# A change to a kernel

A Trainium2 kernel in raw Bass. Each change is traced through the code before it is run; then its result is given, and at the end why.

## The inputs

From the reference program:

~~~python
kernel_name = 'mk_macaron_d1_jaxref_r8_7b21a2'
_drawn_inputs = setup_inputs
def setup_inputs(seed: int=0):
    np.random.seed(seed)
    _w = jnp.asarray
    def _L0_attn_setup():
        import jax, jax.numpy as jnp
        import numpy as np
        HIDDEN = 256
        N_HEADS = 16
        N_KV_HEADS = 4
        HEAD_DIM = 128
        THETA = 10000.0
        MASK_NEG = -2.3819763e+38
        def apply_rotary_emb(x, theta=THETA):
            B, S, H, D = x.shape
            half = D // 2
            freqs = 1.0 / theta ** (jnp.arange(0, D, 2, dtype=jnp.float32) / D)
            ang = jnp.arange(S, dtype=jnp.float32)[:, None] * freqs[None, :]
            cos = jnp.cos(ang)[None, :, None, :]
            sin = jnp.sin(ang)[None, :, None, :]
            xf = x.astype(jnp.float32)
            x1, x2 = (xf[..., :half], xf[..., half:])
            real = x1 * cos - x2 * sin
            imag = x1 * sin + x2 * cos
            return jnp.concatenate([real, imag], axis=-1).astype(x.dtype)
        key = jax.random.key(seed)
        k1, k2, k3 = jax.random.split(key, 3)
        B, S = (2, 256)
        lim_qkv = 1.0 / np.sqrt(HIDDEN)
        lim_o = 1.0 / np.sqrt(N_HEADS * HEAD_DIM)
        x = jax.random.normal(k1, (B, S, HIDDEN), dtype=jnp.float32)
        Wqkv = jax.random.uniform(k2, (HIDDEN, (N_HEADS + 2 * N_KV_HEADS) * HEAD_DIM), minval=-lim_qkv, maxval=lim_qkv, dtype=jnp.float32)
        Wo = jax.random.uniform(k3, (N_HEADS * HEAD_DIM, HIDDEN), minval=-lim_o, maxval=lim_o, dtype=jnp.float32)
        return {'x': x, 'Wqkv': Wqkv, 'Wo': Wo}
    _L0_attn_in = _L0_attn_setup()
    def _L0_ffn_setup():
        import jax, jax.numpy as jnp
        import numpy as np
        B, T, D, F, E, K = (2, 128, 256, 96, 16, 2)
        key = jax.random.key(seed)
        k0, k1, k2, k3, k4 = jax.random.split(key, 5)
        scale = 0.02
        return {'x': jax.random.normal(k0, (B, T, D), dtype=jnp.float32), 'router_w': jax.random.normal(k1, (D, E), dtype=jnp.float32) * scale, 'gate_w': jax.random.normal(k2, (E, D, F), dtype=jnp.float32) * scale, 'up_w': jax.random.normal(k3, (E, D, F), dtype=jnp.float32) * scale, 'down_w': jax.random.normal(k4, (E, F, D), dtype=jnp.float32) * scale}
    _L0_ffn_in = _L0_ffn_setup()
    _d = {'L0_attn_x': _L0_attn_in['x'], 'L0_attn_Wqkv': _L0_attn_in['Wqkv'], 'L0_attn_Wo': _L0_attn_in['Wo'], 'L0_ffn_router_w': _L0_ffn_in['router_w'], 'L0_ffn_gate_w': _L0_ffn_in['gate_w'], 'L0_ffn_up_w': _L0_ffn_in['up_w'], 'L0_ffn_down_w': _L0_ffn_in['down_w']}
    _x0 = _d['L0_attn_x']
    _d['L0_attn_x'] = jax.random.normal(jax.random.fold_in(jax.random.key(seed), 1), (4, 512, 256), dtype=_x0.dtype)
    del _x0
    return _d
def setup_inputs(seed=0):
    import zlib
    import numpy as np
    out = dict(_drawn_inputs(seed))
    spreads = {}
    factors = {'L0_ffn_router_w': 8.0,
     'L0_ffn_gate_w': 7.789,
     'L0_ffn_up_w': 7.719,
     'L0_ffn_down_w': 7.69}
    for name, (base, spread) in spreads.items():
        noise = np.random.default_rng([zlib.crc32(name.encode()), seed]).standard_normal(out[name].shape)
        drawn = base * np.exp(spread * noise) if base else spread * noise
        out[name] = jnp.asarray(drawn.astype(out[name].dtype))
    for name, factor in factors.items():
        out[name] = (out[name] * factor).astype(out[name].dtype)
    return out
~~~

## The kernel

This version passes the check below. Parts that the changes do not touch are left out, as marked.

~~~python
from contextlib import ExitStack
import concourse.bass as bass
import numpy as np
from concourse import mybir
F32 = mybir.dt.float32
F32R = mybir.dt.float32r
BF16 = mybir.dt.bfloat16
I32 = mybir.dt.int32
ALU = mybir.AluOpType
ACT = mybir.ActivationFunctionType
AX_X = mybir.AxisListType.X
P = 128
# ... lines 13 to 23 left out
class Sizes:
    def __init__(self, x, wqkv, wo, router, gate):
        self.B, self.S, self.D = x
        self.E, _, self.F = gate
        self.T = self.S // P
        self.K = self.D // P
        self.H = wo[0] // P
        self.KV = (wqkv[1] // P - self.H) // 2
        self.G = self.H // self.KV
        self.N = self.B * self.T
        self.GU = 2 * self.K * self.F
        self.UQ = self.KV * 3
        self.UO = self.H // 2
        self.UA = self.UQ + self.UO
# ... lines 38 to 40 left out
def program(nc, A, z, ctx):
    B, S, D, E, F, T, K, G, KV, N = z.B, z.S, z.D, z.E, z.F, z.T, z.K, z.G, z.KV, z.N
    pools = []
    for n, b0, b1 in ((0, 0, 1), (0, 1, B), (1, 0, B - 1), (1, B - 1, B)):
        before = pools[-1] if pools else None
# ... lines 46 to 49 left out
    def sb(name, shape, dt, at=ctx):
# ... lines 51 to 56 left out
    def routing(at, name):
        nt = MT if name == "C" else N
        return {
            "L": sb("L" + name, [P, MT * E], F32, at),
            "cf": sb("cf" + name, [P, K * E + E + 1], F32, at),
            "stats": sb("fstats" + name, [P, nt, 6], F32, at),
# ... lines 63 to 87 left out
    xf = sb("xf", [P, K, S], F32)
# ... lines 89 to 98 left out
    stats = sb("stats", [P, T, 6], F32)
# ... lines 100 to 102 left out
    with ExitStack() as own:
        xT = sb("xT", [P, 2, K * P], F32, own)
# ... lines 105 to 108 left out
    prob1 = sb("prob1", [P, G, S], F32)
    prob0 = sb("prob0", [P, G, S - P], F32)
    prob = [prob0, prob1]
    ropeB = sb("ropeB", [P, 2, S], F32)
    cos = sb("cos", [P, S], F32)
    sin = sb("sin", [P, S], F32)
# ... lines 115 to 128 left out
    w_lo = sem("w_lo")
# ... lines 130 to 169 left out
    acc_in = [sem(f"acc_in{t}") for t in range(N)]
# ... lines 171 to 173 left out
    ax_hi = sem("ax_hi")
    ax_lo = sem("ax_lo")
# ... lines 176 to 201 left out
    def tiles_before(k, b=0):
        g, i = divmod(k, T)
# ... lines 204 to 209 left out
    KCOL, VCOL, VALUES = G, G + 1, G + 2
    LAST_GROUP = UB - T
    LN_GROUP = KV - 2
    ORDER = {
        "pe": """
        S,0,0 S,0,1 T,-1,0 V,-2,2 W,-3,1 T,-1,1 J,0,4 S,0,2 V,-1,0 T,-1,2 S,0,3 V,-1,1 W,-2,0 T,-1,3 S,1,0 S,1,1
        V,-1,2 J,0,0 W,-2,1 V,-1,3 T,0,0 S,1,2 S,1,3 S,2,0 J,0,1 W,-1,0 V,0,0 T,1,0 S,2,1 S,2,2 W,-1,1 J,0,2
        T,1,1 S,2,3 V,1,0 W,0,0 S,3,0 J,0,3 W,0,1 T,2,0 V,1,1 S,3,1 J,0,5 T,2,1 S,3,2 V,2,0 J,0,6 S,3,3 T,2,2
# ... lines 218 to 233 left out
    ORDER_LAST = {
        "pe": """
        S,0,0 S,0,1 T,-1,0 V,-2,2 W,-3,1 T,-1,1 S,0,2 T,-1,2 S,0,3 V,-1,0 W,-2,0 V,-1,1 T,-1,3 S,1,0 V,-1,2 W,-2,1
        T,0,0 S,1,1 V,-1,3 T,0,1 S,1,2 V,0,0 W,-1,0 T,0,2 S,1,3 V,0,1 W,-1,1 S,2,0 V,0,2 T,1,0 S,2,1 T,1,1 S,2,2
        V,1,0 W,0,0 T,1,2 S,2,3 V,1,1 W,0,1 T,1,3 S,3,0 V,1,2 S,3,1 T,2,0 V,1,3 S,3,2 T,2,1 S,3,3 V,2,0 W,1,0
# ... lines 239 to 254 left out
    def group_order(engine, g, table=None, first=False):
        out, due = [], carried.get((engine, g - 1), [])
        for item in (table or ORDER)[engine].split():
# ... lines 258 to 263 left out
            if g == LN_GROUP and what in ("J", "Ja", "Jd") and n == VALUES:
                due = [(after, (what, k, -1 - kk)) for kk, after in enumerate(AX_AFTER[what])]
# ... lines 266 to 269 left out
    AX_AFTER = {"J": (3, 7), "Ja": (2, 5), "Jd": (2, 6)}
# ... lines 271 to 273 left out
    order = [(k, n) for g in range(KV) for w, k, n in group_order("pe", g) if w == "J"]
    JN = len(order)
    JB = JN, (G + 1) * KV, JN - KV
    FIRST = [KCOL, *range(G), VCOL, VALUES]
    def task_count(k, col):
        more, k = divmod(k, UB)
        n = order.index((k, col))
# ... lines 281 to 283 left out
    def first_counts(r):
        return [r, min(r, G + 1), min(r, G + 1)]
    def counts_of(b, k, col, counts):
        return counts or [JB[i] * b + v for i, v in enumerate(task_count(k, col))]
# ... lines 288 to 299 left out
    def rope_slot(col):
        return FIRST.index(col) % 2
# ... lines 302 to 322 left out
    def xh_at(kk):
        return wF[:, XH + kk]
    def xl_at(kk):
        return wF[:, XH + K + kk]
    def qkv_w(g, col, k, part):
        at = (col % 2) * D + k * P
        return wA[:, 2 * (3 * g + col // 2) + part, at:at + P]
    def wo_w(g, h, part):
        hq = G * g + h
        at = (hq % 2) * D
        return wA[:, 2 * (z.UQ + hq // 2) + part, at:at + D]
# ... lines 334 to 351 left out
        flat, at = (wF_flat, 24 * 512 + q.t0 * RW) if q.n == 0 else (wA_flat, 24 * 512)
# ... lines 353 to 377 left out
    def falling(q):
        return ROUTE[q.p]["cf"][:, K * E:(K + 1) * E]
    def slot_index(q):
        return ROUTE[q.p]["cf"][:, (K + 1) * E:(K + 1) * E + 1]
    def upper(q):
        return ROUTE[q.p]["cb"][:, 0:P]
    def ones(q):
        return ROUTE[q.p]["cb"][:, P:2 * P]
    def resets(q):
        at = 2 * P if q.nt == MT else 2 * P + MT * E
        return ROUTE[q.p]["cb"][:, at:at + q.nt * E]
    def lx(q, h):
        return lxC[:, 0] if q.p == 2 else wF_raw[:, 34 + (q.halves + h) % 2]
    XBANKS, GUBANKS, HBANK, YBANK, LXBANKS, A0BANKS = (0, 1), (3, 4), 2, 6, (7, 6), (JBANK, OBANK)
    LOGBANKS = (2, 5, None, 5)
    def rank_bank(q):
        return third_bank(RANKS) if q.p == 2 else LOGBANKS[q.p]
    def lx_bank(q, h):
        return LXBANKS[(q.halves + h) % 2] if q.n == 0 else third_bank(h) if q.p == 2 else JBANK
    def logits_at(q, h, halves=1):
        if q.p == 2:
            return ps[:, third_bank(h), 0:2 * E]
        bank = GUBANKS[1] if q.p == 1 and h < FIRST_HALVES else LOGBANKS[q.p]
        return ps[:, bank, 2 * h * E:2 * (h + halves) * E]
    def ranks_at(q):
        return ps[:, rank_bank(q), MT * E:MT * E + q.nt * E]
    def counts_at(q):
        return ps[:, rank_bank(q), 2 * MT * E:2 * MT * E + E]
    def copies(q, h):
        return (1, 2 + (h >= FIRST_HALVES), 4 + h, 4 + pools[2].nh)[q.p]
    def x_at(s):
        return ps[:, XBANKS[s % 2], 0:K * P]
    def gu_ps(s):
        return ps[:, GUBANKS[s % 2]]
    def h_at(s):
        return ps[0:F, HBANK, 0:P]
    def y_at(s):
        return ps[:, YBANK, 0:D]
    def unit(u):
# ... lines 417 to 423 stand in the diff
    def spread(items, extra, start=0.0, end=1.0):
        items = list(items)
        L = len(items)
        at = [int(L * (start + (end - start) * j / max(len(extra), 1))) for j in range(len(extra))]
        for j, (a, e) in enumerate(zip(at, extra)):
            items.insert(a + j, e)
        return items
    SPLIT_LATE = {"act": (0.3, 0.6), "dve": (0.5, 0.8)}
    GATHERS = {(0, 1): range(12, 16), (0, 3): range(16, 20), (0, 4): range(20, 24), (1, 2): range(24, 28),
               (1, 4): range(28, 32)}
    def turn_of(engine, b):
        out = []
        for g in range(1, KV + 1):
            items = group_order(engine, g, first=b == 0)
            if b == 0 and g == 2 and engine == "pool":
                items = spread(items, [("power", 0, 3)], 0.35, 0.4)
            elif b > 0 and g == 1 and engine == "pool":
                items = items + [("power", 0, (4, 6)[b - 1])]
            if g == 3 and b > 0 and engine == "pool":
                items = spread(items, [("power", 0, (5, 7)[b - 1])], 0.65, 0.7)
            if g == 3 and b > 0 and engine == "dve":
                items = spread(spread(items, [("early", b - 1, n) for n in range(4)], 0.05, 0.55),
                               [("early", b - 1, n) for n in (4, 5)], 0.85, 0.9)
            if (b, g) in GATHERS and engine == "pool":
                items = spread(items, [("gather", 0, j) for j in GATHERS[b, g]], 0.0, 0.5 if g == 1 else 1.0)
            if (b, g) == (0, 1) and engine in ("act", "dve"):
                items = spread(items, [("weights", 0, u) for u in range(LATE, z.UA)], *SPLIT_LATE[engine])
            if b == B - 2 and g == KV:
                items = third_pool(engine, g - KV, items)
                if engine == "pool":
                    items = spread(items, [("power", 0, 2 * B)], 0.8, 0.85)
            out += items
        return out
    SECOND = 3
    EARLY_ROWS = 8
# ... lines 459 to 465 left out
    AFTER = {
        "pe": {0: {"T,0,0": 0, "S,2,0": 1, "T,1,0": 2, "W,-1,1": 3, "T,1,1": 4, "W,0,0": 5, "T,2,0": 6, "V,1,1": 7},
               1: {"T,-1,3": 8, "V,-1,2": 9, "T,0,0": 10, "S,2,0": 11}, 2: {"T,-1,1": 12}},
# ... lines 469 to 481 left out
        return (B - 1) * PB + tiles_before(g * T + i) + j
    def third_pool(engine, g, items):
        due = [(int(len(items) * (start + (end - start) * j / len(steps))), n)
               for start, end, steps in SHARES[engine].get(g, []) for j, n in enumerate(steps)]
        out, after = [], AFTER[engine].get(g, {})
        for at, (what, k, n) in enumerate(items):
            out += [("third", 0, step) for place, step in due if place == at]
            out.append((what, k, n))
            step = after.get(f"{what},{k - (g or KV) * T},{n}")
            if step is not None:
                out.append(("third", 0, step))
        return out + [("third", 0, step) for place, step in due if place >= len(items)]
    def tail_of(engine):
        out = []
        for g in range(1, KV):
            items = [i for i in group_order(engine, g, ORDER_LAST if g == KV - 1 else None)
                     if not (i[0] in ("J", "Ja", "Jd") and i[2] < 0) and i[0] != "ln"]
            out += third_pool(engine, g, items)
        return out
    def steps(n):
        first, second = pools[2 * n:2 * n + 2]
        for i in range(-2, first.ns + second.ns + 2):
            q, at = (first, i) if i < first.ns else (second, i - first.ns)
            yield q, at, first.tiles + i
    def has_tile(n, at):
        return pools[2 * n].tiles <= at < pools[2 * n + 1].end
    def pool_of(at):
        return next(q for q in pools if at < q.end)
    def yo(s):
        at = 36 * 512 + (s % RING) * D
        return wA_flat[:, at:at + D]
    def loaded(s):
        return 16 * (s // XR + 1)
    def stored(s):
        return 16 * (s // RING + 1)
# ... lines 517 to 527 stand in the diff
            return divmod(j, 2)
        b, r = divmod(j, 2 * T)
        k, t = divmod(r, T)
        return b * T + t, k
    def gathers_of(q):
        return range(2 * q.t0, 2 * (q.t0 + q.nt))
    def accumulated(k):
        return 16 * (k + 1)
    ADD_FROM = 7
    def gathered(j):
        return wF_flat[:, (j % GR) * D:(j % GR + 1) * D]
    NORMS = [O["rs"][:, :, pools[p].t0:pools[p].t0 + pools[p].nt] for p in (0, 1)] + [rs[:]] * (2 * B - 2)
    NORMS += [C["rs"][:, :, 0:T], O["rs"][:, :, 0:T]]
    NORMS = list(enumerate(NORMS))
    chain = {"n": 0, "norms": 0}
    block = ctx.enter_context(nc.Block())
    def gate_up_weights(engine, n):
        width = E * z.GU // GU_PARTS
        for i in range(GU_PARTS):
            engine.dma_start((wF_flat, wA_flat)[n][:, GU_AT[n] + i * width:GU_AT[n] + (i + 1) * width],
                             A["wgu"][:, i * width:(i + 1) * width]).then_inc(w_in[n], 16)
    def down_weights(engine, n):
        width = E * D // DN_PARTS
        for i in range(DN_PARTS):
            engine.dma_start(wF_flat[0:F, DN_AT[n] + i * width:DN_AT[n] + (i + 1) * width],
                             A["wdn"][:, i * width:(i + 1) * width]).then_inc(w_in[n], 16)
    @block.sync
    def _(sp):
        def router_constants(q):
            sp.dma_start(ROUTE[q.p]["cf"][:], A["cf"]).then_inc(cf_in, 16)
        def rank_constants(q):
            sp.dma_start(ROUTE[q.p]["cb"][:], A["cb"]).then_inc(cb_in, 16)
        def zero_rows(n):
            end = pools[n].pairs
            sp.dma_start(xs[n][end:end + P, :], zeros()).then_inc(zero_out[n], 16)
# ... lines 563 to 609 left out
        for u in range(LATE, z.UA):
# ... lines 611 to 633 left out
    def _(act):
        def load_unit(u):
            if u == z.UQ:
# ... lines 637 to 642 left out
            nc.scalar.activation(hi, raw, ACT.Copy).then_inc(w_hi, 1)
        def normalise(q, j):
            mv_q, rs_q = ROUTE[q.p]["mv"][:, 4], ROUTE[q.p]["rs"][:, 1]
            t = q.t0 + j
            if q.p < 2:
                act.wait_ge(ln_done, 1)
                at = t
            elif j < early.shape[2]:
                act.wait_ge(ln_done, 1 + j // T + 1)
                mv_q, rs_q, at = early[:, 0], early[:, 1], j
            else:
                act.wait_ge(ln_done, B)
                at = j - early.shape[2]
            if q.p == 2:
                act.wait_ge(proj_done, projected(0 if j < EARLY_ROWS else 1))
            nc.scalar.activation(row(q, j), x[:, t // T, t % T], ACT.Identity, bias=mv_q[:, at:at + 1],
                                 scale=rs_q[:, at:at + 1]).then_inc(xn_done[q.p], 1)
        def lx_copy(q, h):
            at = q.halves + h
            act.wait_ge(lt_done, at + 1)
            if at >= 2:
                act.wait_ge(logit_done, at if q.p == 2 else at - 1)
            nc.scalar.activation(lx(q, h), ps[:, lx_bank(q, h)], ACT.Copy).then_inc(lx_done, 1)
        def gap_tanh(q):
            act.wait_ge(gap_done, q.p + 1)
            nc.scalar.activation(gap(q, 1), gap(q, 0), ACT.Tanh, scale=-0.5).then_inc(gtanh_done, 1)
        def xt_copy(s):
            act.wait_ge(xt_ps, s + 1)
            nc.scalar.activation(xT[:, s % 2], x_at(s), ACT.Copy).then_inc(xt_done, 1)
        def silu(s):
            act.wait_ge(gu_done, s + 1)
            nc.scalar.activation(sg[:, s % 2], gu_ps(s)[:, 0:F], ACT.Silu).then_inc(silu_done, 1)
        def h_copy(s):
            act.wait_ge(ht_ps, s + 1)
            if s >= 2:
# ... lines 678 to 692 stand in the diff
                if has_tile(n, at):
                    silu(at)
                if has_tile(n, at + 2) and (n == 0 or i + 2 >= AHEAD or q.p == 3):
                    xt_copy(at + 2)
                if has_tile(n, at - 1):
                    h_copy(at - 1)
                if n == 0 and split_at(at) is not None:
                    weights(split_at(at))
                if q.n == 0 and load_at(at) is not None:
                    load_unit(load_at(at))
                elif at == 0:
                    act.dma_start(cos[:], A["cos"]).then_inc(tab_in, 16)
                elif at == 2:
                    act.dma_start(sin[:], A["sin"]).then_inc(tab_in, 16)
                if q.p == 1:
                    first_head(i)
                    if i == q.ns - 1:
                        nc.scalar.activation(spare[:, 0:1], exponent[:, 0:1], ACT.Exp)
                elif q.p == 2 and i in (7, 8):
                    lx_copy(pools[3], i - 7)
                elif q.p == 2 and i == 17:
                    gap_tanh(pools[3])
        def ax_part(b, kk, n):
            act.wait_ge(proj_done, n + 1)
            nc.scalar.activation(xh_at(kk), ps[:, JBANK], ACT.Copy).then_inc(proj_act, 1)
        def task(b, k, col, counts=None):
            c = counts_of(b, k, col, counts)
            bank = bank_of_task(k, c)
            if col < 0:
                return ax_part(b, -1 - col, c[0])
            g = k // T + 1
            act.wait_ge(proj_done, c[0] + 1)
            if col == VCOL:
                act.wait_ge(rope_sum, c[1] - slot_left(col))
                nc.scalar.activation(ropeB[:, rope_slot(col)], ps[:, bank], ACT.Copy).then_inc(proj_act, 1)
                return
            if col == VALUES:
                if k >= 0:
                    act.wait_ge(pv_done, b * PB + max(tiles_before(g * T - T), 1))
                nc.scalar.activation(v_at(g, 0), ps[:, bank], ACT.Copy).then_inc(proj_act, 1)
                return
            r = c[1]
            if r >= 2:
                act.wait_ge(rope_sum, r - slot_left(col))
            act.wait_ge(proj_dve, c[2] + 1)
            scale = 1.0 if col == KCOL else SCALE
            slot = rope_slot(col)
            nc.scalar.activation(ropeB[0:HP, slot], ps[HP:P, bank], ACT.Copy, scale=scale)
            nc.scalar.activation(ropeB[HP:P, slot], ps[0:HP, bank], ACT.Copy, scale=scale).then_inc(proj_act, 1)
        def rope_hi(b, k, col, counts=None):
            c = counts_of(b, k, col, counts)
# ... lines 744 to 748 left out
            first, dst, part = (first_k(g), k_at(g, 0), slice(0, S)) if col == KCOL else \
                               (first_q(g, col), q_at(g, col, 0), slice(P, S))
# ... lines 751 to 772 left out
        def do(b, items):
            for what, k, n in items:
# ... lines 775 to 780 left out
                elif what == "Ja":
                    task(b, k, n)
# ... lines 783 to 820 left out
    def _(dve):
# ... lines 822 to 830 left out
        def norm_stats(st, b, t, at):
            step(nc.vector.bn_stats(st[:, at], x[:, b, t]))
# ... lines 833 to 946 left out
                nc.vector.tensor_scalar(tab[:, q.p:q.p + 1], r["cnt"][:, 0:1], float(E - 1), None, ALU.min)\
                  .then_inc(tab_done, 1)
                link(nc.vector.scalar_tensor_tensor(back, base, -float(P), first, ALU.mult, ALU.add))
                link(nc.vector.scalar_tensor_tensor(scratch, base, slot_index(q), back, ALU.is_le, ALU.mult))
                link(nc.vector.tensor_reduce(r["cnt"][:, 1:2], scratch, AX_X, ALU.min))
                link(nc.vector.scalar_tensor_tensor(r["cnt"][:, 1:2], slot_index(q), float(P), r["cnt"][:, 1:2], ALU.mult,
                                                    ALU.add))
                nc.vector.tensor_scalar(begin[:, q.p:q.p + 1], r["cnt"][:, 1:2], float(q.pairs), None, ALU.min)\
                  .then_inc(begin_done, 1)
            else:
                for k in range(2):
                    moved = per_token(q, "lm", 2)
                    link(nc.vector.tensor_tensor(plane(q, 1), plane(q, 2 + k),
                                                 back.rearrange("p (o e) -> p o e", o=1).broadcast_to([P, q.nt, E]),
                                                 ALU.mult))
                    link(nc.vector.tensor_reduce(moved, plane(q, 1), AX_X, ALU.add))
                    link(nc.vector.tensor_tensor(r["pf"][:, k, 0:q.nt], r["pf"][:, k, 0:q.nt], moved, ALU.subtract))
                nc.vector.tensor_copy(pos[:, :, q.t0:q.t0 + q.nt], r["pf"][:, :, 0:q.nt]).then_inc(pos_done, 1)
        def shares(q):
            dve.wait_ge(gtanh_done, q.p + 1)
            tanh = gap(q, 1)
            step(nc.vector.tensor_scalar(row_weights(q), tanh, 0.25, 0.25, ALU.mult, ALU.add))
            nc.vector.tensor_scalar(wgt[:, q.t0:q.t0 + q.nt], tanh, -0.25, 0.25, ALU.mult, ALU.add)\
              .then_inc(weight_done, 1)
            settle()
        def weights_low(u):
            hi, rest, raw = unit(u)
            dve.wait_ge(w_hi, u + 1)
            nc.vector.tensor_tensor(rest, raw, hi.bitcast(F32), ALU.subtract).then_inc(w_lo, 1)
        def h(s):
            dve.wait_ge(silu_done, s + 1)
            nc.vector.tensor_tensor(sg[:, s % 2], sg[:, s % 2], gu_ps(s)[:, F:2 * F], ALU.mult).then_inc(h_done, 1)
        def evacuate(q, s):
            dve.wait_ge(y_ps, s + 1)
            if s >= RING:
# ... lines 982 to 1014 stand in the diff
            m, s = r["mv"][:, :, 0:T], r["rs"][:, :, 0:T]
            if i in (0, 1):
                norm_stats(r["stats"][:], B - 1, 2 * i, 2 * i)
                norm_stats(r["stats"][:], B - 1, 2 * i + 1, 2 * i + 1)
            elif i == 2:
                mean_start(r["stats"][:, 0:T], m)
            elif i == 3:
                rsqrt_start(m, s)
                rsqrt_step(s)
            elif i in (4, 5):
                rows(q, 2 * (i - 4), 2 * (i - 3))
            elif i == 10:
                lcopy(q, 0)
                route(q, 0)
            elif 11 <= i < 17:
                route(q, i - 10)
            elif i == 18:
                shares(q)
                places(q, 0)
            elif 19 <= i < 23:
                places(q, i - 18)
        def experts(n):
            for q, i, at in steps(n):
                if q.p == 2 and i == 0:
                    x_add(B - 1, UB - 1, 0)
                    x_add(B - 1, UB - 1, 1)
                if has_tile(n, at):
                    h(at)
                if q.p == 2 and i == 0:
                    x_add(B - 1, UB - 1, 2)
                    x_add(B - 1, UB - 1, 3)
                    dve.wait_ge(xadd_done, G * UB * B)
                if has_tile(n, at - 2):
                    evacuate(pool_of(at - 2), at - 2)
                if n == 0 and split_at(at - 1) is not None:
                    weights_low(split_at(at - 1))
                if q.p == 1:
                    first_norm(i)
                    do(0, BESIDE["dve"].get(i - q.ns, []))
# ... lines 1054 to 1064 left out
        def third(n):
            q, r = pools[2], C
            m, s = r["mv"][:, :, 0:T], r["rs"][:, :, 0:T]
            if n < 2:
# ... lines 1069 to 1071 left out
                norm_stats(r["stats"][:], B - 2, 2 * n, 2 * n)
                norm_stats(r["stats"][:], B - 2, 2 * n + 1, 2 * n + 1)
            elif n == 2:
                mean_start(r["stats"][:, 0:T], m)
# ... lines 1076 to 1093 left out
        def early_norm(b, n):
            if n < 2:
                if n == 0:
                    dve.wait_ge(xadd_done, G * UB * (b + 1))
                norm_stats(stats, b, 2 * n, 2 * n)
                norm_stats(stats, b, 2 * n + 1, 2 * n + 1)
            elif n == 2:
                mean_start(stats, mv)
# ... lines 1102 to 1109 left out
        def task(b, k, col, counts=None):
            c = counts_of(b, k, col, counts)
            g = k // T + 1
            bank = bank_of_task(k, c)
            if col < 0:
                dve.wait_ge(proj_act, c[0] + 1)
                nc.vector.tensor_tensor(xl_at(-1 - col), ps[:, bank], xh_at(-1 - col).bitcast(F32), ALU.subtract)\
                  .then_inc(proj_dve, 1)
                return
            if col == VALUES:
                dve.wait_ge(proj_act, c[0] + 1)
                nc.vector.tensor_tensor(v_at(g, 1), ps[:, bank], v_at(g, 0).bitcast(F32), ALU.subtract).then_inc(proj_dve, 1)
                return
            dve.wait_ge(proj_done, c[0] + 1)
            r = c[1]
            if r >= 2:
                dve.wait_ge(q_lo, r - slot_left(col))
            nc.vector.scalar_tensor_tensor(xf[:, rope_slot(col)], ps[:, bank], 1.0 if col == KCOL else SCALE, cos[:],
                                           ALU.mult, ALU.mult).then_inc(proj_dve, 1)
        def rope_lo(r):
            dve.wait_ge(q_hi, r + 1)
            hi, lo = (k_at(0, q) if FIRST[r] == KCOL else q_at(0, FIRST[r], q) for q in (0, 1))
            part = slice(0 if FIRST[r] == KCOL else P, S)
            nc.vector.tensor_tensor(lo[:, part], xf[:, r % 2, part], hi[:, part].bitcast(F32), ALU.subtract)\
              .then_inc(q_lo, 1)
# ... lines 1135 to 1165 left out
        def do(b, items):
            for what, k, n in items:
# ... lines 1168 to 1177 left out
                elif what == "Jd":
                    task(b, k, n)
# ... lines 1180 to 1185 left out
                elif n < 2:
                    if n == 0:
                        for t in range(T):
                            dve.wait_ge(acc_in[(b + 1) * T + t], accumulated(1))
                    norm_stats(stats, b + 1, 2 * n, 2 * n)
                    norm_stats(stats, b + 1, 2 * n + 1, 2 * n + 1)
                elif n == 2:
                    mean_start(stats, mv)
# ... lines 1194 to 1202 left out
        def sort_norm(q):
            m, s = (O[name][:, :, q.t0:q.t0 + q.nt] for name in ("mv", "rs"))
            for b in range(q.b0, q.b1):
                dve.wait_ge(x_in[b], 16)
                for t in range(T):
                    norm_stats(O["stats"][:], b, t, b * T + t)
            mean_start(O["stats"][:, q.t0:q.t0 + q.nt], m)
# ... lines 1210 to 1248 left out
    def _(pool):
# ... lines 1250 to 1273 left out
        def gather(n, j):
# ... lines 1275 to 1287 left out
            if k == 1:
                pool.wait_ge(acc_in[t], accumulated(0))
            nc.gpsimd.indirect_dma_start(out=x[:, t // T, t % T], out_offset=None, in_=ys[q.p][:], in_offset=where,
                                         compute_op=ALU.add).then_inc(acc_in[t], 16)
        def rope(b, k, col, counts=None):
            if col < 0 or col == VCOL:
                return
            c = counts_of(b, k, col, counts)
# ... lines 1296 to 1301 left out
        def rope_lo(b, k, col, counts=None):
            c = counts_of(b, k, col, counts)
            g = k // T + 1
            pool.wait_ge(q_hi, c[1] + 1)
            hi, lo = (k_at(g, q) if col == KCOL else q_at(g, col, q) for q in (0, 1))
            part = slice(0 if col == KCOL else P, S)
            nc.gpsimd.tensor_tensor(lo[:, part], xf[:, rope_slot(col), part], hi[:, part].bitcast(F32), ALU.subtract)\
              .then_inc(q_lo, 1)
        def do(b, items):
            for what, k, n in items:
                if what == "PM":
                    rope(b, k, n)
                elif what == "PL":
                    rope_lo(b, k, n)
# ... lines 1316 to 1332 left out
        for r in range(G + 1):
            rope(0, -1, FIRST[r], counts=first_counts(r))
# ... lines 1335 to 1345 left out
    def _(pe):
# ... lines 1347 to 1349 left out
        def logit_transposes(q, h):
# ... lines 1351 to 1358 left out
            for t in range(2):
                for k in range(K):
                    ins = nc.tensor.transpose(ps[:, lx_bank(q, h), (t * K + k) * P:(t * K + k + 1) * P],
                                              row(q, 2 * h + t)[:, k * P:(k + 1) * P], ident[:])
            ins.then_inc(lt_done, 1)
        def logits(q, h):
# ... lines 1365 to 1368 left out
            for t in range(2):
                for k in range(K):
                    ins = mm(logits_at(q, h)[:, t * E:(t + 1) * E], lx(q, h)[:, (t * K + k) * P:(t * K + k + 1) * P],
                             router_w(q, k), k == 0, k == K - 1)
# ... lines 1373 to 1376 left out
            pe.wait_ge(onehot_done, q.p + 1)
            if q.p > 0:
                pe.wait_ge(rank_read, q.p)
            if q.p == 2:
                pe.wait_ge(pt_lo, third_tile(RANKS))
                third["ranks"] = q.p + 1
            R = ranks_at(q)
            mm(R, upper(q), onehot(q, 0), True, False)
            by_tile = onehot(q, 1).rearrange("p (e t) -> p e t", e=E)
            mm(R.rearrange("p (e t) -> p e t", e=E)[:, :, 1:q.nt], ones(q), by_tile[:, :, 0:q.nt - 1], False, True)
            mm(counts_at(q), ones(q), by_tile[:, :, q.nt - 1], True, True).then_inc(rank_done, 1)
        def expert_of(q, s):
            return nc.values_load(tab[s:s + 1, q.p:q.p + 1], engines=[mybir.EngineType.PE], min_val=0, max_val=E - 1,
                                  skip_runtime_bounds_check_because="the table holds the least of E - 1 and a count")
        def tile_transposes(q, s):
            pe.wait_ge(xg_in[s % XR], loaded(s))
            for k in range(K):
                ins = nc.tensor.transpose(x_at(s)[:, k * P:(k + 1) * P], tile_at(q, s)[:, k * P:(k + 1) * P], ident[:])
            ins.then_inc(xt_ps, 1)
        def gate_up(q, s, e):
            pe.wait_ge(xt_done, s + 1)
            if s == 1:
                pe.wait_ge(lcopy_done, copies(pools[1], 0))
            for k in range(K):
                ins = mm(gu_ps(s)[:, 0:2 * F], xT[:, s % 2, k * P:(k + 1) * P], gu_w(q.n, e * z.GU + k * 2 * F, 2 * F),
                         k == 0, k == K - 1)
            ins.then_inc(gu_done, 1)
        def h_transpose(s):
            pe.wait_ge(h_done, s + 1)
            nc.tensor.transpose(h_at(s), sg[:, s % 2], ident[:]).then_inc(ht_ps, 1)
        def down(q, s, e):
            pe.wait_ge(ht_done, s + 1)
            if s == pools[2].tiles:
                pe.wait_ge(xadd_done, G * UB * B - G // 2)
            if s >= 1:
# ... lines 1412 to 1433 stand in the diff
            elif q.p == 2 and i in (6, 7):
                logit_transposes(pools[3], i - 6)
            elif q.p == 2 and i in (8, 9):
                logits(pools[3], i - 8)
            elif q.p == 2 and i == 17:
                ranks(pools[3])
        def experts(n):
            e = {}
            def load_expert(at):
                q = pool_of(at)
                if at == q.tiles:
                    pe.wait_ge(tab_done, q.p + 1)
                e[at] = expert_of(q, at - q.tiles)
            load_expert(pools[2 * n].tiles)
            for q, i, at in steps(n):
                if has_tile(n, at):
                    gate_up(q, at, e[at])
                if has_tile(n, at + 2) and (n == 0 or i + 2 >= AHEAD or q.p == 3):
                    tile_transposes(pool_of(at + 2), at + 2)
                if has_tile(n, at) and has_tile(n, at + 1):
                    load_expert(at + 1)
                if has_tile(n, at - 2):
                    down(q, at - 2, e[at - 2])
                if has_tile(n, at - 1):
                    h_transpose(at - 1)
                beside(q, i)
        def bank_free(k, c):
            if k >= 0:
                pe.wait_ge(proj_act, c[0])
                pe.wait_ge(proj_dve, c[2])
            elif 2 <= c[0]:
                pe.wait_ge(proj_act, c[0] - 1)
                pe.wait_ge(proj_dve, min(c[0] - 1, G + 1))
        def ax_transposes(b, kk, c):
            pe.wait_ge(axn_done, 2 * b + 2)
            pe.wait_ge(proj_act, c[0])
            pe.wait_ge(proj_dve, c[2])
            for t in range(T):
                ins = nc.tensor.transpose(ps[:, JBANK, t * P:(t + 1) * P], work[:, t * D + kk * P:t * D + (kk + 1) * P], ident[:])
            ins.then_inc(proj_done, 1)
        def task(b, k, col, counts=None):
            c = counts_of(b, k, col, counts)
            if col < 0:
                return ax_transposes(b + 1, -1 - col, c)
            bank_free(k, c)
            bank = bank_of_task(k, c)
            g = (k // T + 1) % KV
            if col == VALUES:
                pe.wait_ge(proj_act, c[0])
                for t in range(T):
                    ins = nc.tensor.transpose(ps[:, bank, t * P:(t + 1) * P], ropeB[:, rope_slot(VCOL), t * P:(t + 1) * P],
                                              ident[:])
            else:
                o = ps[:, bank]
                for kk in range(K):
                    mm(o, qkv_w(g, col, kk, 0), xh_at(kk), kk == 0, False)
                    mm(o, qkv_w(g, col, kk, 1), xh_at(kk), False, False)
                    ins = mm(o, qkv_w(g, col, kk, 0), xl_at(kk), False, kk == K - 1)
            ins.then_inc(proj_done, 1)
        def scores_of(b, k, h):
            g, u = divmod(k, T)
# ... lines 1495 to 1506 left out
            else:
                mm(o, q_at(g, h, 0)[:, rows], k_at(g, 0)[:, 0:(i + 1) * P], True, False)
                mm(o, q_at(g, h, 0)[:, rows], k_at(g, 1)[:, 0:(i + 1) * P], False, False)
                mm(o, q_at(g, h, 1)[:, rows], k_at(g, 0)[:, 0:(i + 1) * P], False, False)
            mm(o[:, rows], identb[:], causal[:], False, True).then_inc(s_done, 1)
        def prob_transposes(b, k, j):
            tb = tiles_before(k, b) + j
            if not (b == 0 and tb < 2):
                pe.wait_ge(pt_lo, b * PB + tb - 1)
            if third["logits"]:
                pe.wait_ge(lcopy_done, third["logits"])
            if third["ranks"]:
                pe.wait_ge(rank_read, third["ranks"])
            for h in range(G):
                if j == 0:
                    pe.wait_ge(exp_done, b * UB * G + k * G + h + 1)
                ins = nc.tensor.transpose(ps[:, TBANK + tb % 2, h * P:(h + 1) * P], prob[k % 2][:, h, j * P:(j + 1) * P],
                                          ident[:])
            ins.then_inc(pt_done, 1)
        def values_of(b, k, j):
            g, u = divmod(k, T)
            i = tile_of(b, k)
            tb = tiles_before(k, b) + j
            pe.wait_ge(pt_lo, b * PB + tb + 1)
            if j == 0:
                if not (b == 0 and k == 0):
                    pe.wait_ge(a_lo, b * UB + k)
                if u == 0:
                    pe.wait_ge(proj_dve, JB[2] * b + values_use(g))
            keys = slice(j * P, (j + 1) * P)
            o = ps[:, OBANK]
            mm(o, v_at(g, 0)[:, keys], pT_at(tb, 0), j == 0, False)
            mm(o, v_at(g, 1)[:, keys], pT_at(tb, 0), False, False)
            mm(o, v_at(g, 0)[:, keys], pT_at(tb, 1), False, j == i).then_inc(pv_done, 1)
        def project(b, k, half):
# ... lines 1542 to 1547 stand in the diff
                pe.wait_ge(proj_dve, G + 2 + JB[2] * (B - 1) + sum(n >= 0 and n != VCOL and u < LAST_GROUP for u, n in order))
            elif b == B - 1 and LAST_GROUP < k and wo_bank(b, k, half) != OBANK:
                pe.wait_ge(xadd_done, G * (b * UB + k - 1) + 2 * half + 2)
            elif wo_bank(b, k, half) == WBANK:
                pe.wait_ge(xadd_done, G * (b * UB + k) + 2 * half)
            if b == 0 and k == 3 * T and half == 0:
                pe.wait_ge(w_lo, z.UA)
            for h in (2 * half, 2 * half + 1):
                o = ps[:, wo_bank(b, k, half), (h % 2) * D:(h % 2) * D + D]
                rows = slice(h * P, (h + 1) * P)
                mm(o, a_at(k, 0)[:, rows], wo_w(g, h, 0), True, False)
                mm(o, a_at(k, 0)[:, rows], wo_w(g, h, 1), False, False)
                ins = mm(o, a_at(k, 1)[:, rows], wo_w(g, h, 0), False, True)
            ins.then_inc(wo_done, 1)
        def do(b, items):
            for what, k, n in items:
                if what == "S":
                    scores_of(b, k, n)
                elif what == "T":
                    prob_transposes(b, k, n)
                elif what == "V":
                    values_of(b, k, n)
                elif what == "W":
                    project(b, k, n)
                elif what == "J":
                    task(b, k, n)
                elif what == "X":
                    tile_transposes(pools[2], pools[2].tiles + n)
                elif n == 12:
                    ranks(pools[2])
                elif n % 2 == 0:
                    logit_transposes(pools[2], n // 2)
                else:
                    logits(pools[2], n // 2)
        pe.wait_ge(ident_in, 16)
# ... lines 1583 to 1603 left out
def layouts(L0_attn_x, L0_attn_Wqkv, L0_attn_Wo, L0_ffn_router_w, L0_ffn_gate_w, L0_ffn_up_w, L0_ffn_down_w):
# ... lines 1605 to 1609 left out
    B, S, D, T, K, H, KV, G, E, F, N = z.B, z.S, z.D, z.T, z.K, z.H, z.KV, z.G, z.E, z.F, z.N
    gu = np.stack([gw, uw], axis=2).reshape(E, K, P, 2 * F).transpose(2, 0, 1, 3).reshape(P, E * z.GU)
    w = wqkv.reshape(K, P, H + 2 * KV, P)
    heads = [j for g in range(KV) for j in [*range(G * g, G * g + G), H + g, H + KV + g]]
    qkv = w[:, :, heads].reshape(K, P, z.UQ, 2, P).transpose(2, 1, 3, 0, 4).reshape(z.UQ, P, 512)
# ... lines 1615 to 1617 left out
    ang = np.arange(S, dtype=f)[None, :] * freqs[:, None]
    long, short = np.ones((P, E, (B - 1) * T), f), np.ones((P, E, T), f)
    long[:, :, 0] = short[:, :, 0] = 0
    router = rw.reshape(K, P, E).transpose(1, 0, 2).reshape(P, K * E)
# ... lines 1622 to 1636 left out
def kernel(**inputs):
# ... lines 1638 to 1647 left out
    return y.transpose(0, 2, 1, 3).reshape(z.B, z.S, z.D)
~~~

## The check

Each version is built for the chip and then run in the instruction-level simulator with its race detector on. The run must end, and the outputs must be finite and agree with the reference within bounds. A version can fail by a data race, a semaphore race, a deadlock, NaN or inf, wrong values, a read of memory that it has not written, or a refusal by the build. The simulator fills memory that was never written with NaN and refuses most reads of bytes that still belong to an earlier tile.

## Change 1, to the kernel above

~~~diff
--- before.py
+++ after.py
@@ -417,7 +417,7 @@
         return wA[:, 2 * u], wA[:, 2 * u + 1], wA_raw[:, 2 * u + 1]
     GU_PARTS, DN_PARTS = 4, 2
     W_LANDED = 16 * (GU_PARTS + DN_PARTS)
-    BESIDE = {"pe": {-1: [("S", 0, 0), ("S", 0, 1)], 0: [("J", 0, 4)]}, "dve": {0: [("max", 0, 0), ("max", 0, 1)]}}
+    BESIDE = {"pe": {-1: [("S", 0, 0), ("S", 0, 1)], 1: [("J", 0, 4)]}, "dve": {0: [("max", 0, 0), ("max", 0, 1)]}}
     def head_of(engine):
         ahead = [item for items in BESIDE.get(engine, {}).values() for item in items]
         return [item for item in group_order(engine, 0) if item[1] >= 0 and item not in ahead]
@@ -517,11 +517,13 @@
     def last_in(r, end):
         return max(s for s in range(end) if s % RING == r)
     LOAD_FROM, SPLIT_FROM, LATE = 1, 9, z.UA - 2
+    NORM_FROM = 16
+    TASK_AT = [28, 30, 32, 34, 36, 37, 38]
     def split_at(at):
-        u, odd = divmod(at - SPLIT_FROM, 2)
+        u, odd = divmod(at - SPLIT_FROM, 3)
         return u if odd == 0 and 0 <= u < LATE else None
     def load_at(at):
-        u, odd = divmod(at - LOAD_FROM, 2)
+        u, odd = divmod(at - LOAD_FROM, 3)
         return u if odd == 0 and 0 <= u < LATE else None
     def pair(n, j):
         if n == 1:
@@ -678,15 +680,15 @@
                 act.wait_ge(y_ps, s - 1)
             nc.scalar.activation(hT[0:F, s % 2], h_at(s), ACT.Copy).then_inc(ht_done, 1)
         def first_head(i):
-            if i in (23, 24):
-                kk = i - 23
+            if i - NORM_FROM - 10 in range(K):
+                kk = i - NORM_FROM - 10
                 act.wait_ge(a0T_done, 1)
                 nc.scalar.activation(xh_at(kk), ps[:, A0BANKS[kk]], ACT.Copy).then_inc(ax_hi, 1)
-            r, odd = divmod(i - 28, 2)
-            if odd == 0 and 0 <= r <= G:
+            if i - 3 in TASK_AT[:G + 1]:
+                r = TASK_AT.index(i - 3)
                 rope_hi(0, -1, FIRST[r], counts=first_counts(r))
-            r, odd = divmod(i - 26, 2)
-            if odd == 0 and 0 <= r < G + 3:
+            if i - 1 in TASK_AT:
+                r = TASK_AT.index(i - 1)
                 task(0, -1, FIRST[r], counts=first_counts(r))
         def experts(n):
             for q, i, at in steps(n):
@@ -982,33 +984,32 @@
                 dve.wait_ge(y_out[s % RING], stored(s - RING))
             nc.vector.tensor_scalar(yo(s), y_at(s), tile_at(q, s)[:, D:D + 1], None, ALU.mult).then_inc(y_evac, 1)
         def first_norm(i):
-            if 12 <= i < 12 + T:
-                dve.wait_ge(acc_in[i - 12], accumulated(1))
-                norm_stats(stats, 0, i - 12, i - 12)
-            elif i == 16:
+            t = i - NORM_FROM
+            if 0 <= t < T:
+                dve.wait_ge(acc_in[t], accumulated(1))
+                norm_stats(stats, 0, t, t)
+            elif t == T:
                 mean_start(stats, mv)
-            elif i == 17:
                 rsqrt_start(mv, rs)
-            elif i == 19:
+            elif t == T + 2:
                 rsqrt_step(rs)
-            elif i in (20, 21):
-                for t in range(2 * (i - 20), 2 * (i - 19)):
+            elif t in (T + 3, T + 4):
+                for t in range(2 * (t - T - 3), 2 * (t - T - 2)):
                     ins = nc.vector.tensor_scalar(a0_row(t), x[:, 0, t], mv[:, 0, t:t + 1], rs[:, 1, t:t + 1],
                                                   ALU.subtract, ALU.mult)
                 ins.then_inc(axn_done, 1)
-            elif i == 24:
+            elif t == T + 7:
                 for kk in range(K):
                     dve.wait_ge(ax_hi, kk + 1)
                     nc.vector.tensor_tensor(xl_at(kk), ps[:, A0BANKS[kk]], xh_at(kk).bitcast(F32), ALU.subtract)\
                       .then_inc(ax_lo, 1)
                 dve.wait_ge(tab_in, 32)
-            r, odd = divmod(i - 29, 2)
-            if odd == 0 and 0 <= r <= G:
-                rope_lo(r)
-            r, odd = divmod(i - 25, 2)
-            if odd == 0 and 0 <= r <= G:
+            if i - 4 in TASK_AT[:G + 1]:
+                rope_lo(TASK_AT.index(i - 4))
+            if i in TASK_AT[:G + 1]:
+                r = TASK_AT.index(i)
                 task(0, -1, FIRST[r], counts=first_counts(r))
-            elif i == 25 + 2 * (G + 2) + 1:
+            elif i == TASK_AT[-1] + 1:
                 task(0, -1, VALUES, counts=first_counts(G + 2))
         def last_pool(i):
             q, r = pools[3], O
@@ -1412,22 +1413,22 @@
                 pe.wait_ge(y_evac, s)
             mm(y_at(s), hT[0:F, s % 2], dn_w(q.n, e * D, D), True, True).then_inc(y_ps, 1)
         def beside(q, i):
+            if q.p == 1 and i in TASK_AT:
+                r = TASK_AT.index(i)
+                if r == 0:
+                    pe.wait_ge(w_lo, z.UQ)
+                    pe.wait_ge(ax_hi, K)
+                    pe.wait_ge(ax_lo, K)
+                task(0, -1, FIRST[r], counts=first_counts(r))
             if q.p == 1 and i - q.ns in BESIDE["pe"]:
                 do(0, BESIDE["pe"][i - q.ns])
-            elif q.p == 1 and i == 22:
+            elif q.p == 1 and i == NORM_FROM + 9:
                 pe.wait_ge(axn_done, 2)
                 for kk in range(K):
                     for t in range(T):
                         ins = nc.tensor.transpose(ps[:, A0BANKS[kk], t * P:(t + 1) * P],
                                                   a0_row(t)[:, kk * P:(kk + 1) * P], ident[:])
                 ins.then_inc(a0T_done, 1)
-            elif q.p == 1 and 0 <= i - 25 < 2 * (G + 3) and (i - 25) % 2 == 0:
-                if i == 25:
-                    pe.wait_ge(w_lo, LATE)
-                    pe.wait_ge(ax_hi, K)
-                    pe.wait_ge(ax_lo, K)
-                r = (i - 25) // 2
-                task(0, -1, FIRST[r], counts=first_counts(r))
             elif q.p == 2 and i == 0:
                 project(B - 1, UB - 1, 0)
                 project(B - 1, UB - 1, 1)
@@ -1542,6 +1543,7 @@
             g = (k // T) % KV
             pe.wait_ge(a_lo, b * UB + k + 1)
             if b == 0 and k == 0 and half == 0:
+                pe.wait_ge(w_lo, LATE)
                 pe.wait_ge(y_evac, NFIRST)
             elif wo_bank(b, k, half) == JBANK and k == LAST_GROUP:
                 pe.wait_ge(proj_act, projected(KV - 1))
~~~

### Trace

1. Hunks in order.
- `BESIDE["pe"]`: `J,0,4` moves from step ns to ns+1.
- `NORM_FROM = 16` and `TASK_AT = [28,30,32,34,36,37,38]` are new. `split_at` and `load_at` go from stride 2 to 3 (wA units; `w_hi`, `w_lo`).
- ACT `first_head`: new steps for the xh copies (`a0T_done`, `ax_hi`, A0BANKS), `rope_hi` and `task`.
- DVE `first_norm`: norm, a0 rows, xl, `rope_lo` and `task` move (`stats`, `mv`, `rs`, `axn_done`, `ax_lo`, xf). `rsqrt_start` joins `mean_start`.
- PE `beside`: the task block becomes a separate `if`, and its wait falls from `LATE` to `z.UQ`. The a0 transposes move to step 25.
- PE `project`: gains `wait_ge(w_lo, LATE)` at b=0, k=0, half=0.

2. Sizes. B=4, T=4, K=2, G=4, KV=4, E=16, UQ=12, UA=20, LATE=18, and `FIRST = [4,0,1,2,3,5,6]` has seven entries, as `TASK_AT` does. The `ns` formula is left out. Worst-case top-2 tiling gives 1024/128+15 = 23 tiles for pool 0 and 3072/128+15 = 39 for pool 1, so 62 in layer 0. `steps(0)` then ends at at=63, which is i=40 in pool 1.

3. Do all moved events still occur by i=40?
- PE tasks run at 28..38.
- ACT tasks run at 29,31,33,35,37,38,39, and `rope_hi` at 31,33,35,37,39.
- DVE tasks run at 28,30,32,34,36, with VALUES at `TASK_AT[-1] + 1` = 39. `rope_lo` runs at 32,34,36,38,40.
- PE S items run at 38 and `J,0,4` at 40.

The last DVE event lands exactly on the last trip. Nothing is dropped with ns=39.

4. Loads and splits. Loads come at at=1+3u, the last (u=17) at 52. ACT splits come at 9+3u, the last at 60. DVE uses `split_at(at - 1)`, so its last is at=61. All fit.

The `elif at == 0` and `elif at == 2` table loads need `load_at` to be None there. divmod(-1,3) and divmod(1,3) have remainders 2 and 1, so cos and sin still load. At at=-2, u=-1 is rejected.

Fewer loads are outstanding than before: units 0 to 2 are issued when unit 0 is split at 9. The lines of `load_unit` are left out, but each load still precedes its split.

5. Weight wait. The first PE task reads `qkv_w`, units 3g+col//2, so units 0..11 across all groups. `weights_low(11)` runs at at=43, i=20, before PE 28, and DVE increments `w_lo` in order, so `w_lo >= 12` means units 0..11 are complete.

Who else relied on 18? `wo_w` reads unit 12+hq//2. Group 0 reads 12 and 13, and the first W with b=0 is k=0, half=0, which now carries `pe.wait_ge(w_lo, LATE)`. It covers 12..17. Units 18 and 19 are read by group 3, closed by `pe.wait_ge(w_lo, z.UA)` at k=3T.

6. Norm chain. Stats run at DVE 16..19, each behind `acc_in[t]`. Mean and `rsqrt_start` come at 20, the step at 22, rows at 23 and 24 with two `axn_done` increments. PE transposes at 25 behind `axn_done` 2. ACT copies at 26 and 27 behind `a0T_done`. DVE subtracts at 27 behind `ax_hi`, then waits for `tab_in`. PE task 0 at 28 waits for `ax_hi` 2 and `ax_lo` 2, so both A0BANKS are fully read before the banks are rewritten.

Is adjacency of `mean_start` and `rsqrt_start` a hazard? The Trainium skill's Vector page warns that the DRAIN does not make a same-engine read-after-write safe. The bodies of these helpers are left out. The instructions formerly between them were h, evacuate and splits, with no printed wait on the mean's result, so no printed wait was removed.

7. Slots and banks for the first tasks.
- xf: DVE 32 does `rope_lo(0)` before task 2, 34 does 1 before 3, 36 does 2 before 4. Each slot is read before its rewrite, guarded by `q_lo`.
- ropeB: ACT 31 does `rope_hi(0)` then task 1, and so on. New is task 5 (VCOL, slot 1) at 38 before `rope_hi(4)` at 39. It needs pool rope 3 finished, i.e. `rope_sum` 4. Its own wait is `c[1] - slot_left(col)` = 5 minus a value from a left-out function; the last slot-1 user is r=3, so 1 is what fits. The wait itself is unchanged.
- PSUM: PE r=5 waits `proj_act` 4 and `proj_dve` 4; r=6 waits `proj_act` 6 by the explicit VALUES wait, which also closes the ropeB read. `J,0,4` at 40 uses the k>=0 form, waiting for both evacuations of VALUES.

8. Deadlock at the tail, by hand.
- PE 38: `gate_up(61)`, `down(59)`, `h_transpose(60)`, VALUES, then S,0,0 and S,0,1. VALUES needs ACT 38's VCOL copy. ACT 38 first does `silu(61)` and `h_copy(60)`, both fed by PE work earlier in 38. VCOL needs PE 37. No cycle.
- DVE 38: `h(61)`, `evacuate(59)`, `weights_low(17)` (ACT split at at=60, i=37), `rope_lo(3)` (ACT 37). Free.
- PE 39: `down(60)`, `h_transpose(61)` need ACT 38 and DVE 38.
- ACT 39: `h_copy(61)` needs PE 39; then `rope_hi(4)` and VALUES, which needs PE 38.
- DVE 39: `evacuate(60)` needs PE 39; VALUES needs ACT 39; the two max items need the S items of PE 38.
- PE 40: `down(61)` needs DVE 39; `J,0,4` needs DVE 39.
- DVE 40: `rope_lo(4)` needs ACT 39. The later `Jd` for slot 0 comes after it.

9. What do S,0,0 and S,0,1 wait for? The head of `scores_of` is left out. They read key and heads 0 and 1, i.e. r=0,1,2: `rope_hi` at ACT 31,33,35 and `rope_lo` at DVE 32,34,36, all before 38. A per-head wait is met. Only a wait for all five ropes would close a cycle: PE 38 on `rope_hi(4)` at ACT 39, behind `h_copy(61)`, which needs PE 39. Before the change `rope_hi(4)` was at 36 and would have hidden such a wait. Nothing printed shows it, so it stays a risk.

10. `beside` structure. At i=38 both `if` blocks run, VALUES then S, matching the intended order. At i=25 neither earlier test hits, so the transposes run. `head_of` still excludes `J,0,4`, because it gathers over all keys.

11. Weighing. Every count, slot and bank traced agrees, and the relaxed weight wait is made good in `project`. The riskiest new access is the Wo read of units 12..17, closed by `pe.wait_ge(w_lo, LATE)`. The residual risk is the unseen wait in `scores_of`, which would show as a hang. The forecast is a pass.

Verdict before the run: it passes the check (chance of passing: 77 in 100).

### Result

The version passed the check.

## Why change 1 passed

A near version deadlocked:

~~~text
DeadlockException: Deadlock detected!
simulate(): machine quiescent with 12 timeline(s) still parked — deadlock:
  Core 0: DVE waits for PL, PL waits for ACT, ACT waits for DVE.
  Core 0: DVE is stuck at I-5376 (TensorScalarPtr, kernel.py:1130): q_lo (Sem239) is 0 and must be >= 1. PL I-9132 (TensorTensor, kernel.py:1311) would add 1, but comes 20 instructions after I-9097, where PL is stuck; 79 more instructions would add to it.
  Core 0: PL is stuck at I-9097 (TensorTensor, kernel.py:1301): proj_act (Sem234) is 2 and must be >= 3. ACT I-1998 (Activation, kernel.py:743) would add 1, but comes 1 instruction after I-1997, where ACT is stuck; 115 more instructions would add to it.
[cut]
~~~

From that version to this one (the hunks that bear on the fault; 3 others are left out):

~~~diff
--- before.py
+++ after.py
@@ -518,6 +518,6 @@
         return max(s for s in range(end) if s % RING == r)
     LOAD_FROM, SPLIT_FROM, LATE = 1, 9, z.UA - 2
-    NORM_FROM = 17
-    TASK_FROM = NORM_FROM + 13
+    NORM_FROM = 16
+    TASK_AT = [28, 30, 32, 34, 36, 37, 38]
     def split_at(at):
         u, odd = divmod(at - SPLIT_FROM, 3)
@@ -681,13 +681,13 @@
             nc.scalar.activation(hT[0:F, s % 2], h_at(s), ACT.Copy).then_inc(ht_done, 1)
         def first_head(i):
-            if i - NORM_FROM - 11 in range(K):
-                kk = i - NORM_FROM - 11
+            if i - NORM_FROM - 10 in range(K):
+                kk = i - NORM_FROM - 10
                 act.wait_ge(a0T_done, 1)
                 nc.scalar.activation(xh_at(kk), ps[:, A0BANKS[kk]], ACT.Copy).then_inc(ax_hi, 1)
-            r = i - TASK_FROM - 3
-            if 0 <= r <= G:
+            if i - 3 in TASK_AT[:G + 1]:
+                r = TASK_AT.index(i - 3)
                 rope_hi(0, -1, FIRST[r], counts=first_counts(r))
-            r = i - TASK_FROM - 1
-            if 0 <= r < G + 3:
+            if i - 1 in TASK_AT:
+                r = TASK_AT.index(i - 1)
                 task(0, -1, FIRST[r], counts=first_counts(r))
         def experts(n):
@@ -991,14 +991,13 @@
             elif t == T:
                 mean_start(stats, mv)
-            elif t == T + 1:
                 rsqrt_start(mv, rs)
-            elif t == T + 3:
+            elif t == T + 2:
                 rsqrt_step(rs)
-            elif t in (T + 4, T + 5):
-                for t in range(2 * (t - T - 4), 2 * (t - T - 3)):
+            elif t in (T + 3, T + 4):
+                for t in range(2 * (t - T - 3), 2 * (t - T - 2)):
                     ins = nc.vector.tensor_scalar(a0_row(t), x[:, 0, t], mv[:, 0, t:t + 1], rs[:, 1, t:t + 1],
                                                   ALU.subtract, ALU.mult)
                 ins.then_inc(axn_done, 1)
-            elif t == T + 8:
+            elif t == T + 7:
                 for kk in range(K):
                     dve.wait_ge(ax_hi, kk + 1)
@@ -1006,11 +1005,10 @@
                       .then_inc(ax_lo, 1)
                 dve.wait_ge(tab_in, 32)
-            r = i - TASK_FROM - 4
-            if 0 <= r <= G:
-                rope_lo(r)
-            r = i - TASK_FROM
-            if 0 <= r <= G:
+            if i - 4 in TASK_AT[:G + 1]:
+                rope_lo(TASK_AT.index(i - 4))
+            if i in TASK_AT[:G + 1]:
+                r = TASK_AT.index(i)
                 task(0, -1, FIRST[r], counts=first_counts(r))
-            elif r == G + 3:
+            elif i == TASK_AT[-1] + 1:
                 task(0, -1, VALUES, counts=first_counts(G + 2))
         def last_pool(i):
~~~

The easiest place to break was the two-slot hand-off of `xf` on the DVE queue. From `r >= 2`, `task` waits, after `proj_done` and before its write of `xf`, with `dve.wait_ge(q_lo, r - slot_left(col))`. For the first column groups those `q_lo` increments come from `rope_lo(r)` on the same engine, which runs its stream in order.

In this version `if i - 4 in TASK_AT[:G + 1]` stands before `if i in TASK_AT[:G + 1]`. With `TASK_AT = [28, 30, 32, 34, 36, 37, 38]`, `rope_lo(0)`, `rope_lo(1)` and `rope_lo(2)` fall at 32, 34 and 36. Each comes just ahead of tasks 2, 3 and 4.

The near version ran one task per step: task 2 at 30 + 2 = 32, `rope_lo(0)` at 30 + 4 = 34. DVE I-5376 therefore waited for `q_lo` 1 while its own producer stood behind it. ACT I-1997, likely waiting on `proj_dve`, and PL I-9097, waiting for `proj_act` 3, were held in turn. The message names PL I-9132 as the next adder of `q_lo`; the DVE self-block is read from the code.

The rule, from the code, is that an engine must issue its own increment before a wait that needs it. The lower weight wait is also covered: `w_lo >= z.UQ` is 12 units for the projections, and `pe.wait_ge(w_lo, LATE)` guards the first output projection.

The trace in hindsight. The forecast was right. Step 7 decided it: `rope_lo(0)` before task 2 at 32, then 1 before 3 at 34 and 2 before 4 at 36, which is the order that the near version lacked. Step 11 ranked the Wo read as riskiest, while the near run points to the `q_lo` order.

Step 2 rested on an assumed tile count, since `ns` is not printed. Step 6 (`mean_start`, `rsqrt_start`), step 7 (`slot_left`) and step 9 (the head of `scores_of`) rested on left-out lines. The pass settles step 9's hang doubt for the simulator and shows no reported race from the joined norm helpers; the chip is not run.

To carry over. When steps of a software pipeline with two slots are packed closer, list for each engine the step of every wait and of the increment on that same engine that feeds it. Check that the increment is issued first, including the code order inside one step.
